# A change to a kernel

A Trainium2 kernel in Tile for eight cores. Each change is traced through the code before it is run; then its result is given, and at the end why.

## The inputs

From the reference program:

~~~python
kernel_name = 'mk_xattn_ffn_d1_seqx_r2_95a615'
~~~

The reference program's inputs, by name, type and shape, before any split over the cores:

~~~text
x: bfloat16 [1, 4096, 512]
ctx_1024: bfloat16 [1, 3202, 512]
L0_xattn_Wq: bfloat16 [512, 512]
L0_xattn_bq: bfloat16 [512]
L0_xattn_Wk: bfloat16 [512, 512]
L0_xattn_bk: bfloat16 [512]
L0_xattn_Wv: bfloat16 [512, 512]
L0_xattn_bv: bfloat16 [512]
L0_xattn_Wo: bfloat16 [512, 512]
L0_xattn_bo: bfloat16 [512]
L0_ffn_W_enc: bfloat16 [512, 1024]
L0_ffn_b_enc: bfloat16 [1024]
L0_ffn_W_s2c: bfloat16 [1024, 64]
L0_ffn_b_s2c: bfloat16 [64]
L0_ffn_Wr: bfloat16 [64, 8]
L0_ffn_br: bfloat16 [8]
L0_ffn_W1: bfloat16 [8, 64, 512]
L0_ffn_b1: bfloat16 [8, 512]
L0_ffn_W2: bfloat16 [8, 512, 64]
L0_ffn_b2: bfloat16 [8, 64]
L0_ffn_W_c2s: bfloat16 [64, 1024]
L0_ffn_b_c2s: bfloat16 [1024]
L0_ffn_W_dec: bfloat16 [1024, 512]
L0_ffn_b_dec: bfloat16 [512]
L0_ffn_ln_g: bfloat16 [512]
L0_ffn_ln_b: bfloat16 [512]
~~~

## The kernel

This version passes the check below. Lines that stand in the diff are not repeated here, as marked.

~~~python
from concourse import mybir, bass
from concourse.masks import make_identity
BF = mybir.dt.bfloat16
F32 = mybir.dt.float32
ALU = mybir.AluOpType
ACTF = mybir.ActivationFunctionType
AX = mybir.AxisListType
SCALE = 32.0 ** -0.5
EPS = 1e-5
SH0, SH1, SH2 = 25.0, 38.0, 52.0
def input_shard_spec():
    return {}
def kernel(tc, ins, outs):
    nc = tc.nc
    out = outs[0]
    x, ctx = ins["x"], ins["ctx_1024"]
    W = {k.split("_", 2)[2]: ins[k] for k in ins if k.startswith("L0_")}
    with (
        tc.sbuf_pool(name="cst", bufs=1) as cst,
        tc.sbuf_pool(name="wk", bufs=2) as wk,
        tc.sbuf_pool(name="wf", bufs=1) as wf,
        tc.sbuf_pool(name="big", bufs=3) as big,
        tc.sbuf_pool(name="pp", bufs=4) as pp,
        tc.psum_pool(name="pS", bufs=3) as pS,
        tc.psum_pool(name="pX", bufs=1) as pX,
        tc.psum_pool(name="pO", bufs=1) as pO,
    ):
# ... lines 28 to 115 stand in the diff
    V.memset(ones25[:], 0.0)
    V.memset(ones25[0:2, :], 1.0)
# ... lines 118 to 148 stand in the diff
    KT25 = mk("KT25", [128, 128])
    KT24 = mk("KT24", [128, 8, 16])
    V25 = mk("V25", [128, 64])
    V.memset(KT25[:], 0.0)
    V.memset(V25[:], 0.0)
    OR = [mk(f"OR{t}", [128, 4, 128]) for t in range(4)]
    LR = [mk(f"LR{t}", [128, 2, 128], F32) for t in range(4)]
    GT = [mk(f"GT{t}", [128, 8, 512]) for t in range(4)]
    shared = [t_[:] for t_ in (*QT, *KT, *VT, V25r, *OR, *LR, *GT)]
    def ln_stats(src, nm):
        st = wk.tile([128, 6], F32, name="st", tag="st")
        V.bn_stats(st[:], src)
        mv = wk.tile([128, 2], F32, name="mv", tag="mv" + nm)
        V.bn_aggr(mv[:], st[:])
        ve = wk.tile([128, 1], F32, name="ve", tag="ve")
        V.tensor_scalar(ve[:], mv[:, 1:2], EPS, None, ALU.add)
# ... lines 165 to 176 stand in the diff
            sem_i[0] += 1
            tot = 0
            for o, i, pat, kind in items:
# ... lines 180 to 232 stand in the diff
                return KT25[p, :]
            if j == 24:
                return KT24[p].rearrange("p R k -> p (R k)")
            return KT[j // 8][p, j % 8, :]
        def vlhs(j, h):
            f = slice(32 * h, 32 * h + 32)
            if j == 25:
                return V25[:, f]
# ... lines 241 to 250 stand in the diff
                n = 256 - c0
                for par in range(2):
                    for h in range(2):
                        v = 2 * par + h
                        T.matmul(S[par][:, h, o0:o0 + n], lhsT=klhs(j, v), rhs=Qf[32 * v:32 * v + 32, q0 + c0:q0 + 256],
                                 start=True, stop=True, skip_group_check=True)
            for par in range(2):
                if b == 0 and chunks[0][0] == 0:
                    A.activation(P[:, par, :, 0:64], S[par][:, :, 0:64], ACTF.Exp, bias=-SH0, scale=SCALE)
# ... lines 260 to 270 stand in the diff
                n = 256 - c0
                st = first and ci == 0
                sp = last and ci == len(chunks) - 1
                on = ones25 if j == 25 else ones
                for q in range(4):
# ... lines 276 to 413 stand in the diff
            ot = wf.tile([128, 512], BF, name="ot", tag="ot")
# ... lines 415 to 452 stand in the diff
~~~

## The check

Each version is built for the chip and then run in the instruction-level simulator with its race detector on. The run must end, and the outputs must be finite and agree with the reference within bounds. A version can fail by a data race, a semaphore race, a deadlock, NaN or inf, wrong values, a read of memory that it has not written, or a refusal by the build. The simulator fills memory that was never written with NaN and refuses most reads of bytes that still belong to an earlier tile. Tile gives a tile its slot at its first write; tiles of one tag take their slots in the order in which the code first writes them, while other ready work may be reordered; a deadlock over slots is found when the kernel is built.

## Change 1, to the kernel above

~~~diff
--- before.py
+++ after.py
@@ -28,88 +28,57 @@
         build(tc, nc, out, x, ctx, W, cst, wk, wf, big, pp, pS, pX, pO)
 def build(tc, nc, out, x, ctx, W, cst, wk, wf, big, pp, pS, pX, pO):
     V, A, G, T = nc.vector, nc.scalar, nc.gpsimd, nc.tensor
-    pid = nc.sync.partition_id()
+    MT = mybir.EngineType
     def mk(name, shape, dt=BF):
         return cst.tile(shape, dt, name=name)
     ident = mk("ident", [128, 128])
-    make_identity(nc, ident[:])
+    wn = {}
+    WT = {n: mk(f"{n}T", [128, 4, 512]) for n in ("Wk", "Wq", "Wv", "Wo")}
+    def load_w(n, eng):
+        wn[n] = big.tile([128, 4, 512], BF, name=f"{n}n", tag="big")
+        eng.dma_start(out=wn[n][:], in_=W[n].rearrange("(m p) i -> p m i", p=128))
+    load_w("Wk", nc.scalar)
+    load_w("Wq", nc.scalar)
+    pid = nc.sync.partition_id()
     xt = [mk(f"xt{t}", [128, 512]) for t in range(4)]
     ct = [mk(f"ct{t}", [128, 512]) for t in range(4)]
-    wn = {}
+    xv = x[0].rearrange("(q R r) f -> R q r f", R=8, r=64)
     def load_x(t):
-        src = x[0, bass.ds(1024 * t + 128 * pid, 128), :].rearrange("(i two) f -> two i f", two=2)
-        for par in range(2):
-            nc.sync.dma_start(out=xt[t][64 * par:64 * par + 64, :], in_=src[par])
+        nc.sync.dma_start(out=xt[t][:].rearrange("(b r) f -> b r f", b=2), in_=xv[bass.ds(pid, 1), 2 * t:2 * t + 2].rearrange("o q r f -> (o q) r f"))
     def load_c(t):
         if t < 3:
             nc.sync.dma_start(out=ct[t][:], in_=ctx[0, bass.ds(1024 * t + 128 * pid, 128), :])
         else:
             nc.sync.dma_start(out=ct[3][0:16, :], in_=ctx[0, bass.ds(3072 + 16 * pid, 16), :])
             nc.sync.dma_start(out=ct[3][16:18, :], in_=ctx[0, 3200:3202, :])
-    def load_w(n, eng):
-        wn[n] = big.tile([128, 4, 512], BF, name=f"{n}n", tag="big")
-        if n in ("Wq", "Wk"):
-            src = W[n].rearrange("(S m c) i -> S c m i", m=4, c=16)
-            for s in range(8):
-                eng.dma_start(out=wn[n][16 * s:16 * s + 16, :, :], in_=src[s])
-        else:
-            eng.dma_start(out=wn[n][:], in_=W[n].rearrange("(m p) i -> p m i", p=128))
+    def row1(ap):
+        return ap.rearrange("(o n) -> o n", o=1)
+    def bcast(t_, ap, n):
+        nc.sync.dma_start(out=t_[:], in_=row1(ap[:]).broadcast_to([128, n]))
+    load_c(0)
     load_x(0)
-    load_c(0)
-    load_w("Wk", nc.scalar)
-    load_w("Wq", nc.sync)
-    load_w("Wv", nc.scalar)
-    bqT = mk("bqT", [128, 4])
-    bkT = mk("bkT", [128, 4])
-    for n, t_ in (("bq", bqT), ("bk", bkT)):
-        src = W[n].rearrange("(S m c) -> S c m", m=4, c=16)
-        for s in range(8):
-            nc.sync.dma_start(out=t_[16 * s:16 * s + 16, :], in_=src[s], allow_slow_non_contiguous=True)
-    def bcast(name, ap, n):
-        t_ = mk(name, [128, n])
-        nc.sync.dma_start(out=t_[:], in_=ap[:].rearrange("(o n) -> o n", o=1).broadcast_to([128, n]))
-        return t_
-    bvb = bcast("bvb", W["bv"], 512)
+    e0 = mk("e0", [128, 512])
+    V.memset(e0[:], 0.0)
+    wrm = pO.tile([128, 512], F32, name="wrm", tag="o")
+    for i in range(8):
+        T.matmul(wrm[:], lhsT=e0[:, 0:128], rhs=e0[:], start=True, stop=True)
+    V.memset(e0[0:1, 0:128], 1.0)
+    one1 = mk("one1", [128, 1])
+    V.memset(one1[:], 1.0)
+    A.activation(one1[:], one1[:], ACTF.Exp, bias=-1.0)
+    brow = {}
+    for n in ("bk", "bq"):
+        brow[n] = mk(n + "r", [128, 512])
+        G.memset(brow[n][:], 0.0)
+    ident_build(nc, ident)
+    for n in ("bk", "bq"):
+        nc.sync.dma_start(out=brow[n][0:1, :], in_=row1(W[n][:]))
+    load_w("Wv", nc.sync)
+    bvb = mk("bvb", [128, 512])
+    bcast(bvb, W["bv"], 512)
+    load_c(1)
     load_x(1)
-    load_c(1)
-    bob = bcast("bob", W["bo"], 512)
-    load_w("Wo", nc.sync)
-    wenc = mk("wenc", [128, 4, 1024])
-    nc.sync.dma_start(out=wenc[:], in_=W["W_enc"].rearrange("(k p) n -> p k n", p=128))
-    ws2c = mk("ws2c", [128, 8, 64])
-    nc.sync.dma_start(out=ws2c[:], in_=W["W_s2c"].rearrange("(k p) n -> p k n", p=128))
-    w1a = mk("w1a", [65, 8, 512])
-    nc.sync.dma_start(out=w1a[0:64], in_=W["W1"].rearrange("e m n -> m e n"))
-    nc.sync.dma_start(out=w1a[64:65], in_=W["b1"].rearrange("(o e) n -> o e n", o=1))
-    w2 = mk("w2", [128, 8, 4, 64])
-    for e in range(8):
-        nc.sync.dma_start(out=w2[:, e], in_=W["W2"][e].rearrange("(k p) n -> p k n", p=128))
-    wc2s = mk("wc2s", [65, 1024])
-    nc.sync.dma_start(out=wc2s[0:64], in_=W["W_c2s"][:, :])
-    nc.sync.dma_start(out=wc2s[64:65], in_=W["b_c2s"][:].rearrange("(o n) -> o n", o=1))
-    wdec = mk("wdec", [128, 8, 512])
-    nc.sync.dma_start(out=wdec[:], in_=W["W_dec"].rearrange("(k p) n -> p k n", p=128))
-    wra = mk("wra", [65, 8])
-    nc.sync.dma_start(out=wra[0:64], in_=W["Wr"][:, :])
-    nc.sync.dma_start(out=wra[64:65], in_=W["br"][:].rearrange("(o n) -> o n", o=1))
-    bs2c = mk("bs2c", [64, 1])
-    nc.sync.dma_start(out=bs2c[:], in_=W["b_s2c"][:].rearrange("(n o) -> n o", o=1), allow_slow_non_contiguous=True)
-    bs2cf = mk("bs2cf", [64, 1], F32)
-    V.tensor_copy(bs2cf[:], bs2c[:])
-    gb = bcast("gb", W["ln_g"], 512)
-    lbb = bcast("lbb", W["ln_b"], 512)
-    rows = {}
-    for n, ap, ln in (("benc", W["b_enc"][:], 1024), ("b2r", W["b2"].rearrange("e m -> (e m)"), 512), ("bdec", W["b_dec"][:], 512)):
-        t_ = mk(n, [128, ln])
-        G.memset(t_[:], 0.0)
-        nc.sync.dma_start(out=t_[0:1, :], in_=ap.rearrange("(o n) -> o n", o=1))
-        rows[n] = t_
-    for t in (2, 3):
-        load_x(t)
-        load_c(t)
-    e0 = mk("e0", [128, 128])
-    V.memset(e0[:], 0.0)
-    V.memset(e0[0:1, :], 1.0)
+    wo_n = None
     ones = mk("ones", [128, 32])
     V.memset(ones[:], 1.0)
     ones25 = mk("ones25", [128, 32])
@@ -118,31 +87,82 @@
     nhalf = mk("nhalf", [128, 1], F32)
     V.memset(nhalf[:], -0.5)
     stat = mk("stat", [128, 4], F32)
-    WT = {n: mk(f"{n}T", [128, 4, 512]) for n in ("Wq", "Wk", "Wv", "Wo")}
+    msk = mk("msk", [128, 2, 64])
+    G.memset(msk[:], 1.0)
+    G.affine_select(msk[:].rearrange("p a (R i) -> p a R i", R=2), msk[:].rearrange("p a (R i) -> p a R i", R=2),
+                    pattern=[[32, 2], [64, 2], [1, 32]], compare_op=ALU.is_ge, fill=0.0, base=0, channel_multiplier=-1)
+    wenc = mk("wenc", [128, 4, 1024])
+    ws2c = mk("ws2c", [128, 8, 64])
+    w1a = mk("w1a", [65, 8, 512])
+    w2 = mk("w2", [128, 32, 64])
+    wc2s = mk("wc2s", [65, 1024])
+    wdec = mk("wdec", [128, 8, 512])
+    wra = mk("wra", [65, 8])
+    bs2c = mk("bs2c", [64, 1])
+    bs2cf = mk("bs2cf", [64, 1], F32)
+    bob, gb, lbb = mk("bob", [128, 512]), mk("gb", [128, 512]), mk("lbb", [128, 512])
+    rows = {n: mk(n, [128, ln]) for n, ln in (("benc", 1024), ("b2r", 512), ("bdec", 512))}
+    gate_t = mk("gate_t", [128, 8])
+    def late_loads():
+        for t_ in rows.values():
+            G.memset(t_[:], 0.0)
+        sy = nc.sync
+        load_w("Wo", sy)
+        sy.dma_start(out=wenc[:], in_=W["W_enc"].rearrange("(k p) n -> p k n", p=128))
+        load_c(2)
+        load_x(2)
+        sy.dma_start(out=rows["benc"][0:1, :], in_=row1(W["b_enc"][:]))
+        sy.dma_start(out=ws2c[:], in_=W["W_s2c"].rearrange("(k p) n -> p k n", p=128))
+        sy.dma_start(out=bs2c[:], in_=W["b_s2c"][:].rearrange("(n o) -> n o", o=1), allow_slow_non_contiguous=True)
+        bcast(bob, W["bo"], 512)
+        sy.dma_start(out=wra[0:64], in_=W["Wr"][:, :])
+        sy.dma_start(out=wra[64:65], in_=row1(W["br"][:]))
+        sy.dma_start(out=w1a[0:64], in_=W["W1"].rearrange("e m n -> m e n"))
+        sy.dma_start(out=w1a[64:65], in_=W["b1"].rearrange("(o e) n -> o e n", o=1))
+        sy.dma_start(out=w2[:], in_=W["W2"].rearrange("e (k p) n -> p (e k) n", p=128))
+        sy.dma_start(out=rows["b2r"][0:1, :], in_=row1(W["b2"].rearrange("e m -> (e m)")))
+        sy.dma_start(out=wc2s[0:64], in_=W["W_c2s"][:, :])
+        sy.dma_start(out=wc2s[64:65], in_=row1(W["b_c2s"][:]))
+        sy.dma_start(out=wdec[:], in_=W["W_dec"].rearrange("(k p) n -> p k n", p=128))
+        sy.dma_start(out=rows["bdec"][0:1, :], in_=row1(W["b_dec"][:]))
+        bcast(gb, W["ln_g"], 512)
+        bcast(lbb, W["ln_b"], 512)
+        load_x(3)
+        load_c(3)
     evc = [0]
-    def evac_copy(o, i):
-        evc[0] += 1
-        if evc[0] % 2:
-            V.tensor_copy(o, i)
-        else:
-            A.activation(o, i, ACTF.Copy)
-    def wtrans(n):
+    def wtrans(n, eng=None):
         if n == "Wo":
             wop = big.tile([128, 4, 512], BF, name="wop", tag="big")
             for m in range(4):
                 G.tensor_copy(wop[:, m, :].rearrange("p (a R c) -> p R a c", a=4, R=8),
                               wn[n][:, m, :].rearrange("p (R a c) -> p R a c", R=8, a=4))
+            yield
         for k in range(4):
-            ps = pS.tile([128, 512], BF, name="ps_wt", tag="S")
+            if n == "Wo":
+                ps = pO.tile([128, 512], BF, name="ps_wt", tag="o")
+            else:
+                ps = pS.tile([128, 512], BF, name="ps_wt", tag="S")
             for m in range(4):
-                if n == "Wo":
-                    src = wop[:, m, 128 * k:128 * k + 128]
-                else:
-                    src = wn[n][:, m, 128 * k:128 * k + 128]
-                T.transpose(ps[:, 128 * m:128 * m + 128], src, ident[:])
-            evac_copy(WT[n][:, k, :], ps[:])
-            yield
-    QT = [mk(f"QT{t}", [128, 8, 64]) for t in range(4)]
+                src = wop if n == "Wo" else wn[n]
+                T.transpose(ps[:, 128 * m:128 * m + 128], src[:, m, 128 * k:128 * k + 128], ident[:])
+            o, i = WT[n][:, k, :], ps[:]
+            if n in ("Wq", "Wk"):
+                o = o.rearrange("p (m S c) -> p S m c", m=4, S=8)
+                i = i.rearrange("p (S m c) -> p S m c", m=4, S=8)
+            if n != "Wo" and k % 2:
+                A.activation(o, i, ACTF.Copy)
+            else:
+                V.tensor_copy(o, i)
+            yield
+    bT = {n: mk(n + "T", [128, 4], F32) for n in ("bk", "bq")}
+    def bias_t(n):
+        bp = mk(n + "p", [128, 512])
+        V.tensor_copy(bp[:].rearrange("p (m S c) -> p S m c", m=4, S=8), brow[n][:].rearrange("p (S m c) -> p S m c", m=4, S=8))
+        ps = pO.tile([128, 4], F32, name="ps_b", tag="o")
+        for m in range(4):
+            T.matmul(ps[:, m:m + 1], lhsT=bp[:, 128 * m:128 * m + 128], rhs=e0[:, 0:1], start=(m == 0), stop=(m == 3), skip_group_check=True)
+        V.tensor_copy(bT[n][:], ps[:])
+    QT = [mk(f"QT{t}", [128, 2, 8, 32]) for t in range(4)]
     KT = [mk(f"KT{t}", [128, 8, 128 if t < 3 else 18]) for t in range(4)]
     VT = [mk(f"VT{t}", [128, 8, 64]) for t in range(3)] + [mk("VT3", [128, 64])]
     V25r = mk("V25r", [2, 8, 64])
@@ -165,12 +185,12 @@
         rs = wk.tile([128, 1], F32, name="rs", tag="rs" + nm)
         G.tensor_tensor(rs[:], ve[:], nhalf[:], ALU.pow)
         return mv, rs
-    def transp(src, n, dst):
-        ps = pO.tile([128, 4, 128], BF, name="ps_t", tag="o")
+    def transp(src, n, dst, pool, tag):
+        ps = pool.tile([128, 4, 128], BF, name="ps_t", tag=tag)
         for k in range(4):
             T.transpose(ps[:, k, 0:n], src[0:n, 128 * k:128 * k + 128], ident[0:n, 0:n])
         V.tensor_copy(dst[:, :, 0:n], ps[:, :, 0:n])
-    with tc.collective(replica_groups=[list(range(8))], shared_outs=shared, sems=14) as cc:
+    with tc.collective(replica_groups=[list(range(8))], shared_outs=shared, sems=16) as cc:
         sem_i = [0]
         def exchange(items):
             sem = cc.sems[sem_i[0]]
@@ -180,53 +200,76 @@
                 sz = {"sizes": {"a": 4, "c": 16}} if "(a c) (S f)" in pat else {}
                 tot += cc.remote_dma_broadcast_einops(o, i, remote_sem=sem, **{kind: pat}, **sz)
             cc.wait_inc(sem, tot, acquire=[it[0] for it in items])
-        def qkv(t):
-            nk = 128 if t < 3 else 18
-            cT = wk.tile([128, 4, 128], BF, name="cT", tag="cT")
-            transp(ct[t], nk, cT)
-            yield
-            ks = wk.tile([128, 4, 128], BF, name="ks", tag="ks")
-            ps = pO.tile([128, 4, 128], F32, name="ps_k", tag="o")
-            for m in range(4):
+        PQ = "R (S c) a f -> S (a c) R f"
+        class Qkv:
+            def __init__(self, t):
+                self.t, self.nk = t, (128 if t < 3 else 18)
+                self.early = t == 0
+            def ps(self, shape, dt, nm):
+                if self.early:
+                    return pS.tile(shape, dt, name=nm, tag="S")
+                return pO.tile(shape, dt, name=nm, tag="o")
+            def c_t(self):
+                self.cT = wk.tile([128, 4, 128], BF, name="cT", tag="cT")
+                transp(ct[self.t], self.nk, self.cT, pO, "o")
+            def k_mm(self):
+                nk = self.nk
+                self.ks = wk.tile([128, 4, 128], BF, name="ks", tag="ks")
+                ps = self.ps([128, 4, 128], F32, "ps_k")
+                for m in range(4):
+                    for k in range(4):
+                        T.matmul(ps[:, m, 0:nk], lhsT=WT["Wk"][:, k, 128 * m:128 * m + 128], rhs=self.cT[:, k, 0:nk],
+                                 start=(m == 0 and k == 0), stop=(m == 3 and k == 3), skip_group_check=True)
+                V.tensor_tensor(self.ks[:, :, 0:nk], ps[:, :, 0:nk], bT["bk"][:].unsqueeze(2).broadcast_to([128, 4, nk]), ALU.add)
+            def ln(self):
+                t = self.t
+                mv, rs = ln_stats(xt[t][:], "q")
+                self.xn = wk.tile([128, 512], BF, name="xn", tag="xn")
+                V.tensor_scalar(self.xn[:], xt[t][:], mv[:, 0:1], rs[:], ALU.subtract, ALU.mult)
+            def x_t(self):
+                self.xT = wk.tile([128, 4, 128], BF, name="xT", tag="xT")
+                transp(self.xn, 128, self.xT, pO, "o")
+            def q_mm(self):
+                self.qs = wk.tile([128, 4, 128], BF, name="qs", tag="qs")
+                ps = self.ps([128, 4, 128], F32, "ps_q")
+                for m in range(4):
+                    for k in range(4):
+                        T.matmul(ps[:, m, :], lhsT=WT["Wq"][:, k, 128 * m:128 * m + 128], rhs=self.xT[:, k, :],
+                                 start=(m == 0 and k == 0), stop=(m == 3 and k == 3), skip_group_check=True)
+                V.tensor_tensor(self.qs[:], ps[:], bT["bq"][:].unsqueeze(2).broadcast_to([128, 4, 128]), ALU.add)
+            def v_mm(self):
+                nk = self.nk
+                self.vs = wk.tile([128, 512], BF, name="vs", tag="vs")
+                ps = self.ps([128, 512], F32, "ps_v")
                 for k in range(4):
-                    T.matmul(ps[:, m, 0:nk], lhsT=WT["Wk"][:, k, 128 * m:128 * m + 128], rhs=cT[:, k, 0:nk],
-                             start=(m == 0 and k == 0), stop=(m == 3 and k == 3), skip_group_check=True)
-            V.tensor_tensor(ks[:, :, 0:nk], ps[:, :, 0:nk], bkT[:].unsqueeze(2).broadcast_to([128, 4, nk]), ALU.add)
-            yield
-            mv, rs = ln_stats(xt[t][:], "q")
-            xn = wk.tile([128, 512], BF, name="xn", tag="xn")
-            V.tensor_scalar(xn[:], xt[t][:], mv[:, 0:1], rs[:], ALU.subtract, ALU.mult)
-            xT = wk.tile([128, 4, 128], BF, name="xT", tag="xT")
-            transp(xn, 128, xT)
-            yield
-            qs = wk.tile([128, 4, 128], BF, name="qs", tag="qs")
-            ps = pO.tile([128, 4, 128], F32, name="ps_q", tag="o")
-            for m in range(4):
-                for k in range(4):
-                    T.matmul(ps[:, m, :], lhsT=WT["Wq"][:, k, 128 * m:128 * m + 128], rhs=xT[:, k, :],
-                             start=(m == 0 and k == 0), stop=(m == 3 and k == 3), skip_group_check=True)
-            V.tensor_tensor(qs[:], ps[:], bqT[:].unsqueeze(2).broadcast_to([128, 4, 128]), ALU.add)
-            yield
-            vs = wk.tile([128, 512], BF, name="vs", tag="vs")
-            ps = pO.tile([128, 512], F32, name="ps_v", tag="o")
-            for k in range(4):
-                T.matmul(ps[0:nk, :], lhsT=cT[:, k, 0:nk], rhs=WT["Wv"][:, k, :], start=(k == 0), stop=(k == 3))
-            V.tensor_tensor(vs[0:nk, :], ps[0:nk, :], bvb[0:nk, :], ALU.add)
-            yield
-            PQ = "R (S c) a f -> S (a c) R f"
-            items = [(QT[t][64 * par:64 * par + 64], qs[:, :, 64 * par:64 * par + 64], PQ, "rearrange") for par in range(2)]
-            items += [(KT[t][64 * par:64 * par + 64], ks[:, :, 0:nk], PQ, "rearrange") for par in range(2)]
-            if t < 3:
-                items.append((VT[t][:], vs[:], "R p (S f) -> S p R f", "rearrange"))
-            else:
-                items.append((VT[3][:], vs[0:16, :], "R p (S f) -> S (R p) f", "rearrange"))
-                items.append((V25r[:], vs[16:18, :], "R p (S f) -> S p R f", "rearrange"))
-            exchange(items)
-            if t == 3:
-                V.tensor_copy(KT24[:], KT[3][:, :, 0:16])
-                V.tensor_copy(KT25[:, 0:2], KT[3][:, 0, 16:18])
-                V.tensor_copy(V25[0:2, :], V25r[:, 0, :])
-            yield
+                    T.matmul(ps[0:nk, :], lhsT=self.cT[:, k, 0:nk], rhs=WT["Wv"][:, k, :], start=(k == 0), stop=(k == 3))
+                V.tensor_tensor(self.vs[0:nk, :], ps[0:nk, :], bvb[0:nk, :], ALU.add)
+            def q_items(self):
+                t = self.t
+                return [(QT[t][64 * par:64 * par + 64, b], self.qs[:, :, 64 * b + 32 * par:64 * b + 32 * par + 32], PQ, "rearrange")
+                        for b in range(2) for par in range(2)]
+            def k_items(self):
+                t = self.t
+                return [(KT[t][64 * par:64 * par + 64], self.ks[:, :, 0:self.nk], PQ, "rearrange") for par in range(2)]
+            def v_items(self):
+                t = self.t
+                if t < 3:
+                    return [(VT[t][:], self.vs[:], "R p (S f) -> S p R f", "rearrange")]
+                return [(VT[3][:], self.vs[0:16, :], "R p (S f) -> S (R p) f", "rearrange"),
+                        (V25r[:], self.vs[16:18, :], "R p (S f) -> S p R f", "rearrange")]
+            def steps(self):
+                self.c_t()
+                self.ln()
+                yield
+                self.k_mm()
+                yield
+                self.x_t()
+                yield
+                self.q_mm()
+                yield
+                self.v_mm()
+                exchange(self.k_items() + self.q_items() + self.v_items())
+                yield
         def klhs(j, v):
             p = slice(32 * v, 32 * v + 32)
             if j == 25:
@@ -241,10 +284,14 @@
             if j == 24:
                 return VT[3][:, f]
             return VT[j // 8][:, j % 8, f]
+        def prep24():
+            V.tensor_copy(KT24[:], KT[3][:, :, 0:16])
+            V.tensor_copy(KT25[:, 0:2], KT[3][:, 0, 16:18])
+            V.tensor_copy(V25[0:2, :], V25r[:, 0, :])
         def qk_exp(b, chunks):
             t, q0 = b // 2, 256 * (b % 2)
             P = pp.tile([128, 2, 2, 512], BF, name="P", tag="P")
-            Qf = QT[t][:].rearrange("p R i -> p (R i)")
+            Qf = QT[t][:].rearrange("p b R i -> p (b R i)")
             S = [pS.tile([128, 2, 512], F32, name=f"S{par}", tag="S") for par in range(2)]
             ncol = chunks[-1][2] + 256 - chunks[-1][1]
             for j, c0, o0, _m in chunks:
@@ -260,11 +307,9 @@
                     A.activation(P[:, par, :, 64:ncol], S[par][:, :, 64:ncol], ACTF.Exp, bias=-SH1, scale=SCALE)
                 else:
                     A.activation(P[:, par, :, 0:ncol], S[par][:, :, 0:ncol], ACTF.Exp, bias=-(SH1 if b == 0 else SH2), scale=SCALE)
-            for j, c0, o0, msk in chunks:
-                if msk:
-                    for par in range(2):
-                        G.affine_select(P[:, par, :, o0:o0 + 64], P[:, par, :, o0:o0 + 64], pattern=[[0, 2], [2, 64]],
-                                        compare_op=ALU.is_ge, fill=0.0, base=par, channel_multiplier=-1)
+            for j, c0, o0, m_ in chunks:
+                if m_:
+                    V.tensor_tensor(P[:, :, :, o0:o0 + 64], P[:, :, :, o0:o0 + 64], msk[:].unsqueeze(2).broadcast_to([128, 2, 2, 64]), ALU.mult)
             return P
         def av(XY, P, chunks, first, last):
             for ci, (j, c0, o0, _m) in enumerate(chunks):
@@ -276,138 +321,151 @@
                     h = q % 2
                     T.matmul(XY[32 * q:32 * q + 32, :, c0:256], lhsT=(vlhs(j, h) if q < 2 else on[:]),
                              rhs=P[:, :, h, o0:o0 + n], start=st, stop=sp, skip_group_check=True)
-        def attention(t):
-            os_ = wk.tile([64, 8, 2, 64], BF, name="os", tag="os")
-            ls_ = wk.tile([128, 8, 2, 64], F32, name="ls", tag="ls")
-            for b in (2 * t, 2 * t + 1):
-                XY = pX.tile([128, 2, 256], F32, name="XY", tag="XY")
-                groups = []
-                nf = min(4 * b, 24)
-                for j in range(0, nf, 2):
-                    groups.append([(j, 0, 0, False), (j + 1, 0, 256, False)])
-                if b < 6:
-                    groups.append([(4 * b, 0, 0, True), (4 * b + 1, 64, 256, True), (4 * b + 3, 192, 448, True)])
-                    groups.append([(4 * b + 2, 128, 0, True)])
-                elif b == 6:
-                    groups.append([(24, 0, 0, True), (25, 64, 256, True)])
-                else:
-                    groups.append([(24, 0, 0, False), (25, 0, 256, False)])
-                prev = None
-                for gi, ch in enumerate(groups):
-                    P = qk_exp(b, ch)
-                    if prev is not None:
-                        av(XY, prev[0], prev[1], prev[2] == 0, False)
-                    prev = (P, ch, gi)
-                    yield
-                av(XY, prev[0], prev[1], prev[2] == 0, True)
-                s0 = 4 * (b % 2)
-                V.tensor_copy(os_[:, s0:s0 + 4], XY[0:64].rearrange("p a (s i) -> p s a i", s=4))
-                V.tensor_copy(ls_[64:128, s0:s0 + 4], XY[64:128].rearrange("p a (s i) -> p s a i", s=4))
-                yield
-            items = [(OR[t][:], os_[:].rearrange("p s a i -> p (s a i)"), "R (a c) (S f) -> S (R c) a f", "rearrange")]
-            for h in range(2):
-                items.append((LR[t][:, h, :], ls_[64 + 32 * h:64 + 32 * h + 16].rearrange("p s a i -> p (s a i)"),
-                              "R c (S f) -> S (R c) f", "rearrange"))
-            exchange(items)
-            yield
-        def ffn(t):
+        def groups_of(b):
+            groups = []
+            nf = min(4 * b, 24)
+            for j in range(0, nf, 2):
+                groups.append([(j, 0, 0, False), (j + 1, 0, 256, False)])
+            if b < 6:
+                groups.append([(4 * b, 0, 0, True), (4 * b + 1, 64, 256, True), (4 * b + 3, 192, 448, True)])
+                groups.append([(4 * b + 2, 128, 0, True)])
+            elif b == 6:
+                groups.append([(24, 0, 0, True), (25, 64, 256, True)])
+            else:
+                groups.append([(24, 0, 0, False), (25, 0, 256, False)])
+            return groups
+        bufs = {}
+        def evac(b, XY):
+            t, b2 = b // 2, b % 2
+            if b2 == 0:
+                bufs[t] = (wk.tile([64, 8, 2, 2, 32], BF, name="os", tag="os"), wk.tile([128, 8, 2, 2, 32], F32, name="ls", tag="ls"))
+            os_, ls_ = bufs[t]
+            V.tensor_copy(os_[:, :, b2], XY[0:64].rearrange("p a (s i) -> p s a i", s=8))
+            V.tensor_copy(ls_[64:128, :, b2], XY[64:128].rearrange("p a (s i) -> p s a i", s=8))
+            if b2 == 1:
+                items = [(OR[t][:], os_[:].rearrange("p s b a i -> p (s b a i)"), "R (a c) (S f) -> S (R c) a f", "rearrange")]
+                for h in range(2):
+                    items.append((LR[t][:, h, :], ls_[64 + 32 * h:64 + 32 * h + 16].rearrange("p s b a i -> p (s b a i)"),
+                                  "R c (S f) -> S (R c) f", "rearrange"))
+                exchange(items)
+        def ffn(t, tail=False):
+            pcnt = [0]
+            def ps1(shape, dt, nm):
+                if tail:
+                    return pS.tile(shape, dt, name=nm, tag="S")
+                return pO.tile(shape, dt, name=nm, tag="o")
             xb = wf.tile([128, 512], F32, name="xb", tag="xb")
             G.tensor_tensor(xb[:], xt[t][:], bob[:], ALU.add)
             rl = wf.tile([128, 2, 128], F32, name="rl", tag="rl")
-            V.reciprocal(rl[:], LR[t][:])
             on = wf.tile([128, 4, 128], BF, name="on", tag="on")
             for h in range(2):
+                V.reciprocal(rl[:, h], LR[t][:, h])
                 V.tensor_tensor(on[:, 2 * h:2 * h + 2], OR[t][:, 2 * h:2 * h + 2], rl[:, h, :].unsqueeze(1).broadcast_to([128, 2, 128]), ALU.mult)
-            jk = wf.tile([128, 256], F32, name="jk", tag="jk")
-            V.scalar_tensor_tensor(jk[:], LR[t][:].rearrange("p a f -> p (a f)"), 1e-5, rl[:].rearrange("p a f -> p (a f)"),
-                                   ALU.mult, ALU.add, accum_out=stat[:, t:t + 1])
-            yield
-            ps = pO.tile([128, 512], F32, name="ps_o", tag="o")
+                if not tail:
+                    yield
+            ps = ps1([128, 512], F32, "ps_o")
             for k in range(4):
                 T.matmul(ps[:], lhsT=on[:, k, :], rhs=WT["Wo"][:, k, :], start=(k == 0), stop=(k == 3))
             x1 = wf.tile([128, 512], F32, name="x1", tag="x1")
             V.tensor_tensor(x1[:], ps[:], xb[:], ALU.add)
-            yield
             mv, rs = ln_stats(x1[:], "f")
             xn = wf.tile([128, 512], BF, name="xn2", tag="xn2")
             V.tensor_scalar(xn[:], x1[:], mv[:, 0:1], rs[:], ALU.subtract, ALU.mult)
             G.tensor_tensor(x1[:], x1[:], lbb[:], ALU.add)
+            yield
+            jk = wf.tile([128, 256], F32, name="jk", tag="jk")
+            V.scalar_tensor_tensor(jk[:], LR[t][:].rearrange("p a f -> p (a f)"), 1e-5, rl[:].rearrange("p a f -> p (a f)"),
+                                   ALU.mult, ALU.add, accum_out=stat[:, t:t + 1])
+            yield
             xT = wf.tile([128, 4, 128], BF, name="xT2", tag="xT2")
-            transp(xn, 128, xT)
-            yield
-            def sigm(ps, nm):
-                th = wf.tile([128, 8, 128], BF, name="th", tag="th")
+            transp(xn, 128, xT, pS if tail else pO, "S" if tail else "o")
+            yield
+            def sigm(ps, sg, hf):
+                th = wf.tile([128, 4, 128], BF, name="th", tag="th")
                 A.activation(th[:], ps[:], ACTF.Tanh, scale=0.5)
-                sg = wf.tile([128, 8, 128], BF, name="sg", tag="sg" + nm)
-                V.tensor_scalar(sg[:], th[:], 0.5, 0.5, ALU.mult, ALU.add)
-                return sg
-            ps = pS.tile([128, 8, 128], F32, name="ps_e", tag="S")
-            for m in range(8):
-                for k in range(4):
-                    T.matmul(ps[:, m, :], lhsT=wenc[:, k, 128 * m:128 * m + 128], rhs=xT[:, k, :],
-                             start=(m % 4 == 0 and k == 0), stop=False, skip_group_check=True)
-                T.matmul(ps[:, m, :], lhsT=rows["benc"][:, 128 * m:128 * m + 128], rhs=e0[:], start=False, stop=(m % 4 == 3), skip_group_check=True)
-            sg = sigm(ps, "e")
-            yield
-            ps = pO.tile([64, 128], F32, name="ps_s", tag="o")
+                V.tensor_scalar(sg[:, 4 * hf:4 * hf + 4], th[:], 0.5, 0.5, ALU.mult, ALU.add)
+            sg = wf.tile([128, 8, 128], BF, name="sge", tag="sge")
+            for hf in range(2):
+                ps = ps1([128, 4, 128], F32, "ps_e")
+                for m4 in range(4):
+                    m = 4 * hf + m4
+                    for k in range(4):
+                        T.matmul(ps[:, m4, :], lhsT=wenc[:, k, 128 * m:128 * m + 128], rhs=xT[:, k, :],
+                                 start=(m4 == 0 and k == 0), stop=False, skip_group_check=True)
+                    T.matmul(ps[:, m4, :], lhsT=rows["benc"][:, 128 * m:128 * m + 128], rhs=e0[:, 0:128], start=False, stop=(m4 == 3), skip_group_check=True)
+                sigm(ps, sg, hf)
+                yield
+            ps = ps1([64, 128], F32, "ps_s")
             for m in range(8):
                 T.matmul(ps[:], lhsT=ws2c[:, m, :], rhs=sg[:, m, :], start=(m == 0), stop=(m == 7))
             ca = wf.tile([65, 128], BF, name="ca", tag="ca")
             V.memset(ca[64:65, :], 1.0)
             V.tensor_scalar(ca[0:64, :], ps[:], bs2cf[:], None, ALU.add)
             yield
-            pr = pO.tile([128, 8], F32, name="ps_r", tag="o")
+            pr = ps1([128, 8], F32, "ps_r")
             T.matmul(pr[:], lhsT=ca[:], rhs=wra[:], start=True, stop=True)
             lg = wf.tile([128, 8], F32, name="lg", tag="lg")
             V.tensor_copy(lg[:], pr[:])
+            hs = big.tile([128, 8, 512], BF, name="hs", tag="big")
+            def w1(e):
+                ph = ps1([128, 4, 128], F32, "ps_h")
+                for m in range(4):
+                    T.matmul(ph[:, m, :], lhsT=w1a[:, e, 128 * m:128 * m + 128], rhs=ca[:],
+                             start=(m == 0), stop=(m == 3), skip_group_check=True)
+                if tail and e % 2:
+                    A.activation(hs[:, e, :], ph[:].rearrange("p m f -> p (m f)"), ACTF.Relu)
+                else:
+                    V.tensor_scalar(hs[:, e, :], ph[:].rearrange("p m f -> p (m f)"), 0.0, None, ALU.max)
+            w1(0)
             m8 = wf.tile([128, 8], F32, name="m8", tag="m8")
             V.max(m8[:], lg[:])
             ex = wf.tile([128, 8], F32, name="ex", tag="ex")
             V.tensor_scalar(ex[:], lg[:], m8[:, 0:1], None, ALU.subtract)
             A.activation(ex[:], ex[:], ACTF.Exp)
+            yield
+            w1(1)
             g8 = wf.tile([128, 8], F32, name="g8", tag="g8")
             sm = wf.tile([128, 1], F32, name="sm", tag="sm")
             V.scalar_tensor_tensor(g8[:], lg[:], m8[:, 1:2], ex[:], ALU.is_ge, ALU.mult, accum_out=sm[:])
             V.reciprocal(sm[:], sm[:])
             V.tensor_scalar(g8[:], g8[:], sm[:], None, ALU.mult)
             yield
-            hs = big.tile([128, 8, 512], BF, name="hs", tag="big")
-            for e2 in range(4):
-                ph = pS.tile([128, 2, 512], F32, name="ps_h", tag="S")
-                for q in range(2):
-                    for m in range(4):
-                        T.matmul(ph[:, q, 128 * m:128 * m + 128], lhsT=w1a[:, 2 * e2 + q, 128 * m:128 * m + 128], rhs=ca[:],
-                                 start=(m == 0), stop=(m == 3), skip_group_check=True)
-                V.tensor_scalar(hs[:, 2 * e2:2 * e2 + 2, :], ph[:], 0.0, None, ALU.max)
-                yield
-            py = pO.tile([128, 8, 64], F32, name="ps_y", tag="o")
-            T.matmul(py[:], lhsT=e0[:], rhs=rows["b2r"][:], start=True, stop=False, skip_group_check=True)
+            for e in range(2, 8):
+                w1(e)
+                yield
+            py = ps1([128, 8, 64], F32, "ps_y")
+            T.matmul(py[:], lhsT=e0[:, 0:128], rhs=rows["b2r"][:], start=True, stop=False, skip_group_check=True)
             for e in range(8):
                 for m in range(4):
-                    T.matmul(py[:, e, :], lhsT=hs[:, e, 128 * m:128 * m + 128], rhs=w2[:, e, m, :],
+                    T.matmul(py[:, e, :], lhsT=hs[:, e, 128 * m:128 * m + 128], rhs=w2[:, 4 * e + m, :],
                              start=False, stop=(e == 7 and m == 3), skip_group_check=True)
-                if e == 3:
-                    yield
+                if e in (2, 5):
+                    yield True
             yg = wf.tile([128, 8, 64], BF, name="yg", tag="yg")
             V.tensor_tensor(yg[:], py[:], g8[:].unsqueeze(2).broadcast_to([128, 8, 64]), ALU.mult)
             yield
-            pe_ = pO.tile([64, 128], F32, name="ps_eo", tag="o")
+            pe_ = ps1([64, 128], F32, "ps_eo")
             for e in range(8):
                 T.matmul(pe_[:], lhsT=yg[:, e, :], rhs=ident[:], start=(e == 0), stop=(e == 7))
             ea = wf.tile([65, 128], BF, name="ea", tag="ea")
             V.memset(ea[64:65, :], 1.0)
             V.tensor_copy(ea[0:64, :], pe_[:])
             yield
-            ps = pS.tile([128, 8, 128], F32, name="ps_c", tag="S")
-            for m in range(8):
-                T.matmul(ps[:, m, :], lhsT=wc2s[:, 128 * m:128 * m + 128], rhs=ea[:],
-                         start=(m % 4 == 0), stop=(m % 4 == 3), skip_group_check=True)
-            sg = sigm(ps, "c")
-            yield
-            pd = pO.tile([128, 512], F32, name="ps_d", tag="o")
-            T.matmul(pd[:], lhsT=e0[:], rhs=rows["bdec"][:], start=True, stop=False)
+            sg = wf.tile([128, 8, 128], BF, name="sgc", tag="sgc")
+            for hf in range(2):
+                ps = ps1([128, 4, 128], F32, "ps_c")
+                for m4 in range(4):
+                    m = 4 * hf + m4
+                    T.matmul(ps[:, m4, :], lhsT=wc2s[:, 128 * m:128 * m + 128], rhs=ea[:],
+                             start=(m4 == 0), stop=(m4 == 3), skip_group_check=True)
+                sigm(ps, sg, hf)
+                yield
+            pd = ps1([128, 512], F32, "ps_d")
+            T.matmul(pd[:], lhsT=e0[:, 0:128], rhs=rows["bdec"][:], start=True, stop=False)
             for m in range(8):
                 T.matmul(pd[:], lhsT=sg[:, m, :], rhs=wdec[:, m, :], start=False, stop=(m == 7))
+                if m == 3:
+                    yield True
             mv, rs = ln_stats(pd[:], "d")
             dg = wf.tile([128, 512], F32, name="dg", tag="dg")
             V.scalar_tensor_tensor(dg[:], pd[:], mv[:, 0:1], gb[:], ALU.subtract, ALU.mult)
@@ -415,38 +473,93 @@
             V.scalar_tensor_tensor(ot[:], dg[:], rs[:], x1[:], ALU.mult, ALU.add)
             yield
             exchange([(GT[t][:], ot[:], "R p f -> S p R f", "repeat")])
-            dst = out[0, 1024 * t:1024 * t + 1024, :].rearrange("(r i two) f -> two i r f", r=8, two=2)
-            for par in range(2):
-                nc.sync.dma_start(out=dst[par], in_=GT[t][64 * par:64 * par + 64])
+            for b2 in range(2):
+                r0 = 1024 * t + 512 * b2
+                nc.sync.dma_start(out=out[0, r0:r0 + 512, :].rearrange("(R r) f -> r R f", R=8), in_=GT[t][64 * b2:64 * b2 + 64])
             yield
         def run(g):
             for _ in g:
                 pass
-        def interleave(main, n_main, sides):
-            side = [s for s in sides]
-            acc = 0.0
-            total = sum(n for _, n in side)
-            def nxt():
-                while side:
-                    try:
-                        next(side[0][0])
-                        return
-                    except StopIteration:
-                        side.pop(0)
-            for _ in main:
-                acc += total / n_main
-                while acc >= 1.0:
-                    acc -= 1.0
-                    nxt()
-            while side:
-                nxt()
-        run(wtrans("Wk"))
-        run(wtrans("Wq"))
-        run(wtrans("Wv"))
-        run(qkv(0))
-        NF, NQ = 17, 7
-        interleave(attention(0), 8, [(qkv(1), NQ), (wtrans("Wo"), 4)])
-        interleave(attention(1), 16, [(qkv(2), NQ), (ffn(0), NF)])
-        interleave(attention(2), 24, [(qkv(3), NQ), (ffn(1), NF)])
-        interleave(attention(3), 29, [(ffn(2), NF)])
-        run(ffn(3))
+        with tc.manual_schedule(engines={MT.PE, MT.Activation, MT.DVE, MT.Pool}):
+            q0 = Qkv(0)
+            run(wtrans("Wk"))
+            q0.c_t()
+            bias_t("bk")
+            q0.k_mm()
+            exchange(q0.k_items())
+            q0.ln()
+            run(wtrans("Wq"))
+            q0.x_t()
+            bias_t("bq")
+            q0.q_mm()
+            exchange(q0.q_items())
+            run(wtrans("Wv"))
+            q0.v_mm()
+            exchange(q0.v_items())
+            V.tensor_copy(wenc[0:1, 0, 0:8], q0.vs[0:1, 0:8])
+            late_loads()
+            slots = [(b, gi, ch) for b in range(8) for gi, ch in enumerate(groups_of(b))]
+            first_slot = {}
+            for i, (b, gi, ch) in enumerate(slots):
+                if gi == 0:
+                    first_slot[b] = i
+            NS = len(slots)
+            D = 3
+            jobs = [
+                [Qkv(1).steps(), 5, 0, first_slot[2] - 2, 0.0],
+                [wtrans("Wo"), 5, 4, first_slot[2] + 2, 0.0],
+                [Qkv(2).steps(), 5, first_slot[2], first_slot[4] - 5, 0.0],
+                [ffn(0), 23, first_slot[2] + D, first_slot[4] + 6, 0.0],
+                [Qkv(3).steps(), 5, first_slot[4], first_slot[6] - 8, 0.0],
+                [ffn(1), 23, first_slot[4] + D, first_slot[6] + 3, 0.0],
+                [ffn(2), 23, first_slot[6] + D, NS - 1, 0.0],
+            ]
+            held = [None]
+            def side(i):
+                for job in jobs:
+                    if job[1] > 0 and i >= job[2]:
+                        job[4] += job[1] / max(job[3] - i, 1)
+                while True:
+                    if held[0] is not None:
+                        job = held[0]
+                        if job[4] < 1.0:
+                            return
+                    else:
+                        ready = [jb for jb in jobs if jb[4] >= 1.0 and jb[1] > 0]
+                        if not ready:
+                            return
+                        job = ready[0]
+                    job[4] -= 1.0
+                    job[1] -= 1
+                    held[0] = job if next(job[0], None) else None
+                    yield
+            prev = None
+            XYs = {}
+            for i, (b, gi, ch) in enumerate(slots):
+                if b == 6 and gi == 0:
+                    prep24()
+                if gi == 0:
+                    XYs[b] = None
+                P = qk_exp(b, ch)
+                sd = side(i)
+                next(sd, None)
+                if prev is not None:
+                    pb, pgi, pch, pP, pl = prev
+                    if pgi == 0:
+                        XYs[pb] = pX.tile([128, 2, 256], F32, name="XY", tag="XY")
+                    av(XYs[pb], pP, pch, pgi == 0, pl)
+                    if pl:
+                        evac(pb, XYs[pb])
+                run(sd)
+                if i == 2:
+                    V.tensor_copy(bs2cf[:], bs2c[:])
+                last = i + 1 == NS or slots[i + 1][0] != b
+                prev = (b, gi, ch, P, last)
+            for job in jobs:
+                run(job[0])
+            pb, pgi, pch, pP, pl = prev
+            av(XYs[pb], pP, pch, False, True)
+            evac(pb, XYs[pb])
+            run(ffn(3, True))
+def ident_build(nc, ident):
+    make_identity(nc, ident[:])
~~~

### Trace

1. The diff by hunk.
- Set-up: `load_x` takes rows through `xv`; Wq and Wk load in natural row order; `e0` grows to [128,512]; new `wrm`, `one1`, `brow`, `msk`; weight loads move to `late_loads`.
- `wtrans`: the permutation moves into the evacuation; Wo uses `pO`. New `bias_t`. QT becomes [128,2,8,32].
- `transp` takes pool and tag; sems go from 14 to 16; `qkv` becomes class `Qkv` with five steps.
- `prep24` is split off; masking becomes a multiply by `msk`; `attention` becomes `groups_of`, `evac` and a slot list.
- `ffn`: halved PSUM tiles, `yield True` inside open accumulations.
- Driver: `manual_schedule`, `jobs`, `side`, `held`, then leftovers.

2. Space. PSUM: pS 3 × 4 KiB is six banks, pX one, pO one: eight. SBUF in bytes with 32-byte padding: cst 126912 (GT 32768, WT 16384, wenc, w1a and wdec 8192 each, xt and ct 8192, KT 6432, four groups of 4096 in w2, QT, OR and LR, rows 4096, bob/gb/lbb 3072, VT 3200, brow and bp 4096, the rest small). wk 2 × 12544 = 25088; wf 19104; big 3 × 8192 = 24576; pp 4 × 4096 = 16384. The sum is 212064 against about 208 KiB. It fits by about 750 bytes, counting the unused `gate_t`.

3. Does the new row order agree on both sides? Core R holds row 1024t+512b+64R+r at partition 64b+r. `q_items` sends columns 64b+32par.. to `QT[t][64*par.., b]`, so Qf column 256b+32R+i is query 512b+64R+32par+i. For chunk 4b+c, c0 = 64c starts at R = 2c, and the mask keeps 64R'+32par+i−p ≥ 0, which is the pattern `[[32, 2], [64, 2], [1, 32]]` with multiplier −1. `evac` writes flat index 64b+32a+i per core, the same row order. These agree.

4. `xt[t][:].rearrange("(b r) f -> b r f", b=2)` puts r, a whole-partition step, in dim 1. The Trainium skill's DMA page warns that the DGE takes partitions from dim 0 only. Steps 64 rows and 1 row fold into one dim of 128, so whether the pattern reaches the queue unfolded is not shown. This stays open as a possible fault.

5. Weight permutation: `o` "(m S c) -> S m c" receives `i` "(S m c) -> S m c", so column 128m+16S+c holds output 64S+16m+c, as PQ needs. `bias_t` applies the same order and multiplies by `e0[:, 0:1]`, 1 in row 0 only; `brow` is zeroed first. This closes.

6. The slot list. `groups_of` lengths for b = 0..7 are 2, 4, 6, 8, 10, 12, 13, 13, so first_slot is 0, 2, 6, 12, 20, 30, 42, 55 and NS = 68. Jobs: Qkv(1) 0 to 4, Qkv(2) 6 to 15, ffn(0) 9 to 26, Qkv(3) 20 to 34, ffn(1) 23 to 45, ffn(2) 45 to 67.

7. Do the step counts match the generators? `Qkv.steps` yields five times and Wo yields 1+4 = 5. `ffn` without tail: the h loop gives #1, #2; after `lbb` #3; after jk #4; after transp #5; two sigmoid halves #6, #7; ca #8; w1(0) and ex #9; w1(1) and g8 #10; w1(2..7) #11 to #16; `if e in (2, 5)` gives True at #17, #18; yg #19; ea #20; two c halves #21, #22; `if m == 3: yield True` #23; ot #24; end #25. The job holds 23, so its last counted step is a `yield True`.

8. What happens at the 23rd step? `job[1] -= 1` gives 0, then `held[0] = job if next(job[0], None) else None` stores the job. On the next pass `if job[4] < 1.0: return` decides. Credit is added only under `if job[1] > 0 and i >= job[2]`, so a held job with count 0 gains none. The question is whether its leftover credit is at least 1.

9. ffn(0) by hand (credit after steps, count left): i=9 adds 23/17: .35, 22. i=10: .73, 21. i=11: .13, 19. i=14: .29, 15. i=17: .39, 11. i=19: .19, 8. i=21 adds 7/5: .92, 6, paused at #17 and held. i=22 adds 6/4: 2.42, steps #18 and #19, which clear the hold; .42, 4. i=23: .76, 3. i=24: .26, 1. i=25 adds 1: 1.26, step #23, leaving .26 with count 0 and held. From there every `side` call returns at once, for all later i.

10. How far is Qkv(3) by then? Its credit is 5/14 at i=20, .74 at i=21, 1.16 at i=22, so one step runs (`c_t`, `ln`). Then .52 at i=23, .92 at i=24, 1.37 at i=25; but ffn(0) stands earlier in `jobs`, is ready at 1.26, and takes #23 first. The hold then blocks Qkv(3). Its k_mm, x_t, q_mm, v_mm and `exchange` are not issued in the loop; only `for job in jobs: run(job[0])` after slot 67 issues them.

11. Readers before that. At i = 42, `if b == 6 and gi == 0: prep24()` runs `V.tensor_copy(KT24[:], KT[3][:, :, 0:16])`, and reads V25r. The only writers of KT[3], V25r, VT[3] and QT[3] are the items of Qkv(3)'s exchange. `qk_exp(6, ...)` also reads QT[3] as moving operand. Tile draws dependencies from earlier accesses in the code; no exchange of Qkv(3) stands earlier, so nothing makes these reads wait for its data. No memset covers KT[3] or QT[3]. The bytes were never written.

12. Remaining places. The hold leaves `ps_d` open in the single `o` slot, but nothing else first-writes `o` until the leftovers, where ffn(0) finishes before the next unfinished job, so no slot cycle comes first. The copy into `wenc[0:1, 0, 0:8]` reads written `vs` and is overwritten by the later load. `bs2cf` is copied at i = 2, after its load in code.

13. Weighing. The stuck hold follows from arithmetic fixed at build time, so it is met on every schedule, ahead of the possible mis-addressing in step 4. The forecast is that the version fails with a read of never-written KT[3], V25r or QT[3] at the start of block 6; NaN further on would be only a consequence.

Verdict before the run: it reads memory that it has not written, or goes out of bounds (chance of passing: 4 in 100).

### Result

The version read memory that it had not written, or went out of bounds.

~~~text
concourse.bass_interp.WorkerFailure: Worker process crashed during simulation: 1 (exit code 1), 2 (exit code 1), 4 (exit code 1), 5 (exit code 1), 6 (exit code 1), 7 (exit code 1), 8 (exit code 1)
Worker 1 raised ValueError: xt0_129: access pattern [[32768, 2], [1, 32768]] at element offset 0, with 2-byte elements, spans bytes [0, 65536) of each partition, counted from the tensor's first byte there, but the tensor's bytes there are [0, 1024). On trn2 a run past the end does not wrap into the next partition: it lands on whatever is allocated after the tensor in the same one. Keep the access inside the tensor, or allocate one tensor that covers the whole range
(The other workers' errors are in this exception's `raised`, and on stderr.)
~~~

## Trying a fix

Step 4 found the reported fault: in `load_x`, splitting `xt[t][:]` gives `xt0_129` a leading step of 64 × 512 = 32768 elements, leaving 65536 bytes in a 1024-byte row. Partition slices cure it. Steps 7 to 11 name a hidden fault: 23 counted steps, where `ffn` yields 25.

~~~diff
--- before.py
+++ after.py
@@ -43,7 +43,7 @@
     xt = [mk(f"xt{t}", [128, 512]) for t in range(4)]
     ct = [mk(f"ct{t}", [128, 512]) for t in range(4)]
-    xv = x[0].rearrange("(q R r) f -> R q r f", R=8, r=64)
     def load_x(t):
-        nc.sync.dma_start(out=xt[t][:].rearrange("(b r) f -> b r f", b=2), in_=xv[bass.ds(pid, 1), 2 * t:2 * t + 2].rearrange("o q r f -> (o q) r f"))
+        for b in range(2):
+            nc.sync.dma_start(out=xt[t][64 * b:64 * b + 64, :], in_=x[0, bass.ds(1024 * t + 512 * b + 64 * pid, 64), :])
     def load_c(t):
         if t < 3:
@@ -510,8 +510,8 @@
                 [wtrans("Wo"), 5, 4, first_slot[2] + 2, 0.0],
                 [Qkv(2).steps(), 5, first_slot[2], first_slot[4] - 5, 0.0],
-                [ffn(0), 23, first_slot[2] + D, first_slot[4] + 6, 0.0],
+                [ffn(0), 25, first_slot[2] + D, first_slot[4] + 6, 0.0],
                 [Qkv(3).steps(), 5, first_slot[4], first_slot[6] - 8, 0.0],
-                [ffn(1), 23, first_slot[4] + D, first_slot[6] + 3, 0.0],
-                [ffn(2), 23, first_slot[6] + D, NS - 1, 0.0],
+                [ffn(1), 25, first_slot[4] + D, first_slot[6] + 3, 0.0],
+                [ffn(2), 25, first_slot[6] + D, NS - 1, 0.0],
             ]
             held = [None]
~~~

Each half now fills 64 whole partitions with rows 1024t+512b+64·pid onward, the order that Q and the output use. With 25 steps the last counted yield is plain, so the hold ends: ffn(0) finishes at slot 25, before ffn(1) writes `x1`, and Qkv(3) finishes near slot 33, before `prep24` at 42. No space is added. The remaining risk is the rest of this large change, whose values no run has yet shown. Chance of passing: 73 in 100.

The patched version passed the check.

The run confirms that the patched version passes in the simulator; it was not run on a chip. The two `load_x` slices cure the reported fault and add no order between engines, but give up the single load per tile. The counts of 25 follow from the code; no run tested them alone. `side` itself would still stall on a job whose last counted yield is True, so another change to `ffn`'s yields calls for a recount.

## Why change 1 failed

The deciding rule is in the message and on the Trainium skill's DMA page: an SBUF side takes its partitions from dim 0 alone, and later steps run on inside one partition. On trn2 such a DMA runs and puts data in unrelated bytes. Before the change, `xt[t][64 * par:64 * par + 64, :]` kept the partitions in dim 0.

The second rule is read from `side` and was not run alone: a held job gains credit only while `job[1] > 0`, so the last step that a job counts must not be a `yield True`.

The trace in hindsight. The forecast reached the outcome by a wrong cause: it put the stuck hold first. Step 4 raised the real fault but left it open. Its "fold into one dim of 128" is false: r folded with f, giving `[1, 32768]`.

Step 13's "ahead of the possible mis-addressing in step 4" is false: the first access refused was `xt0`, loaded in the set-up.

The recount of steps 6 to 10 holds but for rounding (step 9's .39, .76 and .26 are .38, .75 and .25): `ffn(0)` pauses at its 23rd step with count 0 and credit .25, so the hold sticks. No run shows what steps 11 and 12 draw from it. The patched version lacks this fault: each `ffn` job counts 25 steps, so credit still comes after the 23rd and the hold is released.

To carry over. When a DMA's SBUF side is rearranged so that a later dim steps whole partitions, write out its steps and counts and compare each partition's span with the tensor's row. Split the transfer by partition range and do not assume the dims fold back to 128.
